# A change to a kernel

A Trainium2 kernel in raw Bass. Each change is traced through the code before it is run; then its result is given, and at the end why.

## The inputs

From the reference program:

~~~python
kernel_name = 'mk_cond_resid_d2_seqx_r2_655991'
_drawn_inputs = setup_inputs
def setup_inputs(seed: int=0):
    np.random.seed(seed)
    _w = jnp.asarray
    def _rec_inputs():
        import jax
        import jax.numpy as jnp
        _rk = jax.random.key(seed)
        x = -0.0003929 + 0.9999 * jax.random.normal(jax.random.fold_in(_rk, 1), (64, 128, 512), jnp.float32)
        _lenS = 128 - jax.random.randint(jax.random.fold_in(_rk, 7), (64,), 0, max(1, 128 // 4) + 1, jnp.int32)
        _lenS2 = 128 - jax.random.randint(jax.random.fold_in(_rk, 8), (64,), 0, max(1, 128 // 4) + 1, jnp.int32)
        itok_B_0_2 = jax.random.randint(jax.random.fold_in(_rk, 11), (64,), 0, 3, jnp.int32)
        itok_B_0_63 = jax.random.randint(jax.random.fold_in(_rk, 12), (64,), 0, 64, jnp.int32)
        return (x, itok_B_0_2, itok_B_0_63)
    x, itok_B_0_2, itok_B_0_63 = _rec_inputs()
    def _L0_cond_setup():
        import jax, jax.numpy as jnp
        import numpy as np
        NEG_INF = -1e+30
        key = jax.random.key(seed)
        k1, k2, k3, k4, k5 = jax.random.split(key, 5)
        B, S, D, A = (16, 512, 512, 128)
        hidden = jax.random.normal(k1, (B, S, D), dtype=jnp.float32)
        W1 = jax.random.normal(k2, (D, A), dtype=jnp.float32) / np.sqrt(D)
        b1 = jax.random.normal(k3, (A,), dtype=jnp.float32) * 0.01
        v = jax.random.normal(k4, (A,), dtype=jnp.float32) / np.sqrt(A)
        prompt_type_ids = jax.random.randint(k5, (B,), 0, 3, dtype=jnp.int32)
        return {'hidden': hidden, 'W1': W1, 'b1': b1, 'v': v, 'prompt_type_ids': prompt_type_ids}
    _L0_cond_all = _L0_cond_setup()
    _L0_cond_in = {k: v for k, v in _L0_cond_all.items() if k in ('W1', 'b1', 'v')}
    del _L0_cond_all
    def _L1_cond_setup():
        import jax, jax.numpy as jnp
        import numpy as np
        NUM_CATEGORIES = 64
        INPUT_DIM = 512
        HIDDEN_DIM = 512
        B = 128
        S = 64
        key = jax.random.key(seed)
        kx, kc, kw = jax.random.split(key, 3)
        x = jax.random.normal(kx, (B, S, INPUT_DIM), dtype=jnp.float32)
        cat_ids = jax.random.randint(kc, (B,), 0, NUM_CATEGORIES, dtype=jnp.int32)
        W = 0.02 * jax.random.normal(kw, (NUM_CATEGORIES, INPUT_DIM, HIDDEN_DIM), dtype=jnp.float32)
        b = jnp.zeros((NUM_CATEGORIES, HIDDEN_DIM), dtype=jnp.float32)
        return {'x': x, 'cat_ids': cat_ids, 'W': W, 'b': b}
    _L1_cond_all = _L1_cond_setup()
    _L1_cond_in = {k: v for k, v in _L1_cond_all.items() if k in ('W', 'b')}
    del _L1_cond_all
    return {'x': x, 'itok_B_0_2': itok_B_0_2, 'itok_B_0_63': itok_B_0_63, 'L0_cond_W1': _L0_cond_in['W1'], 'L0_cond_b1': _L0_cond_in['b1'], 'L0_cond_v': _L0_cond_in['v'], 'L1_cond_W': _L1_cond_in['W'], 'L1_cond_b': _L1_cond_in['b']}
def setup_inputs(seed=0):
    import zlib
    import numpy as np
    out = dict(_drawn_inputs(seed))
    spreads = {'L1_cond_b': (0.0, 0.1)}
    factors = {'L0_cond_W1': 4.115, 'L0_cond_b1': 8.0, 'L0_cond_v': 3.449}
    for name, (base, spread) in spreads.items():
        noise = np.random.default_rng([zlib.crc32(name.encode()), seed]).standard_normal(out[name].shape)
        drawn = base * np.exp(spread * noise) if base else spread * noise
        out[name] = jnp.asarray(drawn.astype(out[name].dtype))
    for name, factor in factors.items():
        out[name] = (out[name] * factor).astype(out[name].dtype)
    return out
~~~

## The kernel

This version passes the check below.

~~~python
from contextlib import ExitStack
import concourse.bass as bass
from concourse import mybir
ALU = mybir.AluOpType
ACT = mybir.ActivationFunctionType
AXIS_X = mybir.AxisListType.X
F32 = mybir.dt.float32
F32R = mybir.dt.float32r
BF16 = mybir.dt.bfloat16
I32 = mybir.dt.int32
MASKED = -1e30
def program(nc, x, types, cats, w1, b1, v, w, bias, out):
    B, S, D = x.shape
    A = w1.shape[1]
    C = w.shape[0]
    P = 128
    assert S == P and A == P and D % P == 0
    DC = D // P
    HALF = DC // 2
    G = 4
    TURN = 2 * G
    GROUPS = B // G
    TURNS = B // TURN
    NX, NW, NZ, NO, NB = TURN, 4, 2, 4, TURN
    ctx = ExitStack()
    with ctx:
        def sb(name, shape, dt):
            return ctx.enter_context(nc.sbuf_tensor(name, shape, dt))
        def bank(name):
            return ctx.enter_context(nc.psum_tensor(name, [P, 512], F32))
        def sem(name):
            return ctx.enter_context(nc.semaphore(name))
        x_sb = [sb(f"x_sb{i}", [P, D], F32) for i in range(NX)]
        z_sb = [sb(f"z_sb{i}", [P, D], F32) for i in range(NZ)]
        z_hi = [sb(f"z_hi{i}", [P, D], F32R) for i in range(NZ)]
        z_lo = [sb(f"z_lo{i}", [P, D], F32R) for i in range(NZ)]
        out_sb = [sb(f"out_sb{i}", [P, D], F32) for i in range(NO)]
        xT_hi = [sb(f"xT_hi{i}", [P, DC, G * S], F32R) for i in range(2)]
        xT_lo = [sb(f"xT_lo{i}", [P, DC, G * S], F32R) for i in range(2)]
        w_raw = [sb(f"w_raw{i}", [P, DC, D], F32) for i in range(NW)]
        w_hi = [sb(f"w_hi{i}", [P, DC, D], F32R) for i in range(2)]
        w_lo = [sb(f"w_lo{i}", [P, DC, D], F32R) for i in range(2)]
        bias_rows = [sb(f"bias_rows{i}", [2, D], F32R) for i in range(NB)]
        attn = sb("attn", [P, G * S], F32)
        probs = sb("probs", [P, G, S], F32)
        mix = sb("mix", [P, G, S], F32)
        mix_hi = [sb(f"mix_hi{i}", [P, G, S], F32R) for i in range(2)]
        mix_lo = [sb(f"mix_lo{i}", [P, G, S], F32R) for i in range(2)]
        neg_max = sb("neg_max", [P, G], F32)
        row_sum = sb("row_sum", [P, G], F32)
        row_div = sb("row_div", [P, G], F32)
        row_scale = sb("row_scale", [P, G], F32)
        w1_raw = sb("w1_raw", [P, DC, A], F32)
        w1_hi = sb("w1_hi", [P, DC, A], F32R)
        w1_lo = sb("w1_lo", [P, DC, A], F32R)
        b1_col = sb("b1_col", [P, 1], F32)
        v_col = sb("v_col", [P, 1], F32)
        v_wide = sb("v_wide", [P, P], F32)
        ident = sb("ident", [P, P], F32)
        ident_bf = sb("ident_bf", [P, P], BF16)
        penalty = sb("penalty", [P, 3, S], BF16)
        ones = sb("ones", [2, P], F32R)
        b_raw = sb("b_raw", [C, D], F32)
        b_hi = sb("b_hi", [C, D], F32R)
        b_lo = sb("b_lo", [C, D], F32R)
        cat_row = sb("cat_row", [1, B], I32)
        type_all = sb("type_all", [P, B], I32)
        is_prefix = sb("is_prefix", [P, B], F32)
        is_postfix = sb("is_postfix", [P, B], F32)
        type_tmp = sb("type_tmp", [P, B], F32)
        type_row = sb("type_row", [1, B], I32)
        row_i = sb("row_i", [P, 2], I32)
        row_f = sb("row_f", [P, 2], F32)
        seen = sb("seen", [P, B], F32)
        b_split = nc.dram_tensor("b_split", (C, 2, D), F32, kind="Internal").ap()
        ps_xT = [bank("ps_xT0"), bank("ps_xT1")]
        ps_mix = bank("ps_mix")
        ps_scores = bank("ps_scores")
        ps_xw = [bank("ps_xw0"), bank("ps_xw1")]
        ps_pz = [bank("ps_pz0"), bank("ps_pz1")]
        small_in = [sem(f"small_in{i}") for i in range(6)]
        x_in = [sem(f"x_in{i}") for i in range(NX)]
        w_in = [sem(f"w_in{i}") for i in range(NW)]
        bias_in = [sem(f"bias_in{i}") for i in range(NB)]
        out_stored = [sem(f"out_stored{i}") for i in range(NO)]
        b_split_stored = sem("b_split_stored")
        pool_step = sem("pool_step")
        consts_ready = sem("consts_ready")
        setup_step = sem("setup_step")
        b_hi_ready = sem("b_hi_ready")
        b_parts_ready = sem("b_parts_ready")
        w1_hi_ready = sem("w1_hi_ready")
        pe_consts_ready = sem("pe_consts_ready")
        xT_done = sem("xT_done")
        xT_hi_ready = sem("xT_hi_ready")
        xT_lo_ready = sem("xT_lo_ready")
        w_hi_ready = sem("w_hi_ready")
        w_lo_ready = sem("w_lo_ready")
        pre_done = sem("pre_done")
        attn_ready = sem("attn_ready")
        scores_done = sem("scores_done")
        neg_max_ready = sem("neg_max_ready")
        exp_ready = sem("exp_ready")
        div_ready = sem("div_ready")
        scale_ready = sem("scale_ready")
        probs_ready = sem("probs_ready")
        probsT_done = sem("probsT_done")
        mix_ready = sem("mix_ready")
        mix_hi_ready = sem("mix_hi_ready")
        mix_lo_ready = sem("mix_lo_ready")
        xw_done = sem("xw_done")
        z_ready = sem("z_ready")
        z_hi_ready = sem("z_hi_ready")
        z_lo_ready = sem("z_lo_ready")
        pz_done = sem("pz_done")
        out_ready = sem("out_ready")
        block = ctx.enter_context(nc.Block())
        def turns(eng, body):
            body(0, 0, True, False)
            with eng.Fori(1, TURNS - 1) as t:
                body(t, TURN * t, False, False)
            body(TURNS - 1, TURN * (TURNS - 1), False, True)
        @block.sync
        def _(sp):
            def load_x(n, slot):
                sp.dma_start(x_sb[slot][:], x[bass.ds(n, 1)].rearrange("a s d -> (a s) d"))\
                    .then_inc(x_in[slot], 16)
            def load_w(cat, slot):
                sp.dma_start(w_raw[slot][:], w[bass.ds(cat, 1)].rearrange("a (c p) h -> p (a c) h", p=P))\
                    .then_inc(w_in[slot], 16)
            def load_bias(cat, slot):
                sp.dma_start(bias_rows[slot][:].bitcast(F32), b_split[bass.ds(cat, 1)].rearrange("a t h -> (a t) h"))\
                    .then_inc(bias_in[slot], 16)
            sp.dma_start(cat_row[:], cats.rearrange("(a n) -> a n", a=1)).then_inc(small_in[0], 16)
            load_x(0, 0)
            sp.dma_start(w1_raw[:], w1.rearrange("(c p) a -> p c a", p=P)).then_inc(small_in[1], 16)
            load_x(1, 1)
            load_x(2, 2)
            load_x(3, 3)
            sp.dma_start(b1_col[:], b1.rearrange("(p a) -> p a", a=1)).then_inc(small_in[2], 16)
            sp.dma_start(v_col[:], v.rearrange("(p a) -> p a", a=1)).then_inc(small_in[3], 16)
            sp.dma_start(type_all[:], types.rearrange("(a n) -> a n", a=1).to_broadcast([P, B]))\
                .then_inc(small_in[4], 16)
            sp.dma_start(b_raw[:], bias).then_inc(small_in[5], 16)
            sp.wait_ge(small_in[0], 16)
            first_cats = [sp.value_load(cat_row[0:1, k:k + 1], min_val=0, max_val=C - 1) for k in range(NW)]
            load_w(first_cats[0], 0)
            load_x(4, 4)
            load_w(first_cats[1], 1)
            load_x(5, 5)
            load_x(6, 6)
            load_w(first_cats[2], 2)
            load_w(first_cats[3], 3)
            sp.wait_ge(b_parts_ready, 1)
            sp.dma_start(b_split[:, 0, :], b_hi[:].bitcast(F32)).then_inc(b_split_stored, 16)
            sp.dma_start(b_split[:, 1, :], b_lo[:].bitcast(F32)).then_inc(b_split_stored, 16)
            sp.wait_ge(b_split_stored, 32)
            for k in range(NW):
                load_bias(first_cats[k], k)
            def body(t, k0, first, last):
                for s in range(TURN):
                    k = k0 + s
                    if not (last and s + NW >= TURN):
                        cat = sp.value_load(cat_row[0:1, bass.ds(k + NW, 1)], min_val=0, max_val=C - 1)
                    if not first or s >= 2:
                        sp.wait_ge(out_ready, k - 1)
                        sp.dma_start(out[bass.ds(k - 2, 1)].rearrange("a s d -> (a s) d"),
                                     out_sb[(s - 2) % NO][:]).then_inc(out_stored[(s - 2) % NO], 16)
                    if not (last and s + NX - 1 >= TURN):
                        if not first or s >= 1:
                            sp.wait_ge(z_ready, k)
                        load_x(k + NX - 1, (s - 1) % NX)
                    if not (last and s + NW >= TURN):
                        sp.wait_ge(w_lo_ready, 2 * k + 2)
                        load_w(cat, s % NW)
                        load_bias(cat, (s + NW) % NB)
            turns(sp, body)
            for k in (B - 2, B - 1):
                sp.wait_ge(out_ready, k + 1)
                sp.dma_start(out[k], out_sb[k % NO][:]).then_inc(out_stored[k % NO], 16)
            for slot in range(NO):
                sp.wait_ge(out_stored[slot], 16 * (B // NO))
        @block.gpsimd
        def _(pool):
            nc.gpsimd.memset(ident[:], 0.0).then_inc(pool_step, 1)
            nc.gpsimd.memset(ident_bf[:], 0.0).then_inc(pool_step, 1)
            nc.gpsimd.memset(penalty[:], 0.0).then_inc(pool_step, 1)
            pool.wait_ge(pool_step, 3)
            nc.gpsimd.affine_select(out=ident[:], in_=ident[:], compare_op=ALU.not_equal, fill=1.0, base=0,
                                    pattern=[[-1, P]], channel_multiplier=1).then_inc(consts_ready, 1)
            nc.gpsimd.affine_select(out=ident_bf[:], in_=ident_bf[:], compare_op=ALU.not_equal, fill=1.0,
                                    base=0, pattern=[[-1, P]], channel_multiplier=1).then_inc(consts_ready, 1)
            nc.gpsimd.affine_select(out=penalty[:, 0, :], in_=penalty[:, 0, :], compare_op=ALU.is_ge,
                                    fill=MASKED, base=0, pattern=[[-1, S]], channel_multiplier=1)\
                .then_inc(consts_ready, 1)
            nc.gpsimd.affine_select(out=penalty[:, 1, :], in_=penalty[:, 1, :], compare_op=ALU.is_ge,
                                    fill=MASKED, base=0, pattern=[[1, S]], channel_multiplier=-1)\
                .then_inc(consts_ready, 1)
            nc.gpsimd.affine_select(out=penalty[:, 2, :], in_=penalty[:, 2, :], compare_op=ALU.not_equal,
                                    fill=MASKED, base=0, pattern=[[-1, S]], channel_multiplier=1)\
                .then_inc(consts_ready, 1)
            nc.gpsimd.iota(row_i[:, 0:1], pattern=[[0, 1]], base=2 - S, channel_multiplier=1)\
                .then_inc(consts_ready, 1)
            nc.gpsimd.iota(row_i[:, 1:2], pattern=[[0, 1]], base=1, channel_multiplier=-1)\
                .then_inc(consts_ready, 1)
        @block.scalar
        def _(act):
            def split_xT_hi(n, slot, q):
                act.wait_ge(xT_done, n + 1)
                nc.scalar.activation(xT_hi[q][:, :, slot * S:(slot + 1) * S],
                                     ps_xT[slot % 2][:].rearrange("p (c s) -> p c s", c=DC), ACT.Copy)\
                    .then_inc(xT_hi_ready, 1)
            def split_w_hi(raw, slot, half):
                h = slice(half * HALF, (half + 1) * HALF)
                nc.scalar.activation(w_hi[slot][:, h, :], w_raw[raw][:, h, :], ACT.Copy)\
                    .then_inc(w_hi_ready, 1)
            def tanh_group(g):
                act.wait_ge(pre_done, g + 1)
                nc.scalar.activation(attn[:], ps_mix[:], ACT.Tanh, bias=b1_col[:]).then_inc(attn_ready, 1)
            def exp_group(g):
                act.wait_ge(neg_max_ready, g + 1)
                for i in range(G):
                    last = nc.scalar.activation(probs[:, i, :], ps_scores[:, i * S:(i + 1) * S], ACT.Exp,
                                                bias=neg_max[:, i:i + 1], accum_out=row_sum[:, i:i + 1])
                last.then_inc(exp_ready, 1)
            def split_z_hi(k, s):
                act.wait_ge(z_ready, k + 1)
                nc.scalar.activation(z_hi[s % NZ][:], z_sb[s % NZ][:], ACT.Copy).then_inc(z_hi_ready, 1)
            def copy_out(k, s):
                act.wait_ge(pz_done, k + 1)
                nc.scalar.activation(out_sb[s % NO][:], ps_pz[s % 2][:], ACT.Copy).then_inc(out_ready, 1)
            act.wait_ge(small_in[1], 16)
            nc.scalar.activation(w1_hi[:], w1_raw[:], ACT.Copy).then_inc(w1_hi_ready, 1)
            for i in range(G):
                split_xT_hi(i, i, 0)
            act.wait_ge(small_in[2], 16)
            tanh_group(0)
            act.wait_ge(small_in[5], 16)
            nc.scalar.activation(b_hi[:], b_raw[:], ACT.Copy).then_inc(b_hi_ready, 1)
            act.wait_ge(w_in[0], 16)
            split_w_hi(0, 0, 0)
            split_w_hi(0, 0, 1)
            exp_group(0)
            def body(t, k0, first, last):
                for s in range(TURN):
                    k, b, q = k0 + s, s % G, s // G
                    nxt = k - b + G
                    g = 2 * t + q
                    no_next = last and q == 1
                    no_w = last and s == TURN - 1
                    if not no_w:
                        act.wait_ge(w_in[(s + 1) % NW], 16 * ((TURN // NW) * t + (s + 1) // NW + 1))
                        if not first or s >= 1:
                            act.wait_ge(xw_done, k)
                            act.wait_ge(w_lo_ready, 2 * k)
                        split_w_hi((s + 1) % NW, (s + 1) % 2, 0)
                    if b == 1:
                        act.wait_ge(mix_ready, g + 1)
                        if not first:
                            act.wait_ge(pz_done, k - 5)
                        nc.scalar.activation(mix_hi[q][:], mix[:], ACT.Copy).then_inc(mix_hi_ready, 1)
                    if b == 0 and not no_next:
                        if not first or q == 1:
                            act.wait_ge(xw_done, k)
                        split_xT_hi(nxt, 0, 1 - q)
                    if b == 1 and not no_next:
                        split_xT_hi(nxt + 2, 2, 1 - q)
                    if not first or s >= 1:
                        if not first or s >= 1 + NZ:
                            act.wait_ge(pz_done, k - 2)
                        split_z_hi(k - 1, (s - 1) % TURN)
                    if b == 3 and not no_next:
                        exp_group(g + 1)
                    if not first or s >= 2:
                        if not first or s >= 2 + NO:
                            act.wait_ge(out_stored[(s - 2) % NO],
                                        16 * ((TURN // NO) * t + (s - 2) // NO))
                        copy_out(k - 2, (s - 2) % TURN)
                    if b == 2 and not no_next:
                        tanh_group(g + 1)
                    if not no_w:
                        split_w_hi((s + 1) % NW, (s + 1) % 2, 1)
                    if b == 0 and not no_next:
                        split_xT_hi(nxt + 1, 1, 1 - q)
                    if b == 1 and not no_next:
                        split_xT_hi(nxt + 3, 3, 1 - q)
            turns(act, body)
            act.wait_ge(out_stored[(B - 2) % NO], 16 * (B // NO - 1))
            copy_out(B - 2, TURN - 2)
            split_z_hi(B - 1, TURN - 1)
            act.wait_ge(out_stored[(B - 1) % NO], 16 * (B // NO - 1))
            copy_out(B - 1, TURN - 1)
        @block.vector
        def _(dve):
            def split_xT_lo(n, slot, q):
                dve.wait_ge(xT_hi_ready, n + 1)
                part = slice(slot * S, (slot + 1) * S)
                nc.vector.tensor_tensor(xT_lo[q][:, :, part],
                                        ps_xT[slot % 2][:].rearrange("p (c s) -> p c s", c=DC),
                                        xT_hi[q][:, :, part].bitcast(F32), ALU.subtract)\
                    .then_inc(xT_lo_ready, 1)
            def split_w_lo(n, raw, slot, half):
                dve.wait_ge(w_hi_ready, 2 * n + half + 1)
                h = slice(half * HALF, (half + 1) * HALF)
                nc.vector.tensor_tensor(w_lo[slot][:, h, :], w_raw[raw][:, h, :],
                                        w_hi[slot][:, h, :].bitcast(F32), ALU.subtract)\
                    .then_inc(w_lo_ready, 1)
            def max_group(g):
                dve.wait_ge(scores_done, g + 1)
                nc.vector.tensor_reduce(neg_max[:], ps_scores[:].rearrange("p (b l) -> p b l", b=G),
                                        AXIS_X, ALU.max, negate=True).then_inc(neg_max_ready, 1)
            def scale_group(g):
                dve.wait_ge(exp_ready, g + 1)
                nc.vector.tensor_tensor(row_div[:], row_sum[:], seen[:, bass.ds(G * g, G)], ALU.mult)\
                    .then_inc(div_ready, 1)
                dve.wait_ge(div_ready, g + 1)
                nc.vector.reciprocal(row_scale[:], row_div[:]).then_inc(scale_ready, 1)
                dve.wait_ge(scale_ready, g + 1)
                nc.vector.tensor_tensor(probs[:], probs[:],
                                        row_scale[:].rearrange("p (b a) -> p b a", a=1).to_broadcast([P, G, S]),
                                        ALU.mult).then_inc(probs_ready, 1)
            def make_z(k, s):
                dve.wait_ge(xw_done, k + 1)
                nc.vector.tensor_tensor(z_sb[s % NZ][:], ps_xw[s % 2][:], x_sb[s % NX][:], ALU.add)\
                    .then_inc(z_ready, 1)
            def split_z_lo(k, s):
                dve.wait_ge(z_hi_ready, k + 1)
                nc.vector.tensor_tensor(z_lo[s % NZ][:], z_sb[s % NZ][:], z_hi[s % NZ][:].bitcast(F32),
                                        ALU.subtract).then_inc(z_lo_ready, 1)
            def make_mix(g):
                dve.wait_ge(probsT_done, g + 1)
                nc.vector.tensor_tensor(mix[:], ps_mix[:].rearrange("p (b j) -> p b j", b=G),
                                        ident[:].rearrange("p (a j) -> p a j", a=1).to_broadcast([P, G, S]),
                                        ALU.add).then_inc(mix_ready, 1)
            def split_mix_lo(g, q):
                dve.wait_ge(mix_hi_ready, g + 1)
                nc.vector.tensor_tensor(mix_lo[q][:], mix[:], mix_hi[q][:].bitcast(F32), ALU.subtract)\
                    .then_inc(mix_lo_ready, 1)
            nc.vector.memset(ones[:].bitcast(F32), 1.0).then_inc(pe_consts_ready, 1)
            dve.wait_ge(w1_hi_ready, 1)
            nc.vector.tensor_tensor(w1_lo[:], w1_raw[:], w1_hi[:].bitcast(F32), ALU.subtract)\
                .then_inc(pe_consts_ready, 1)
            for i in range(G):
                split_xT_lo(i, i, 0)
            dve.wait_ge(small_in[3], 16)
            nc.vector.tensor_copy(v_wide[:], v_col[:].to_broadcast([P, P])).then_inc(pe_consts_ready, 1)
            dve.wait_ge(small_in[4], 16)
            dve.wait_ge(consts_ready, 7)
            nc.vector.tensor_scalar(is_prefix[:], type_all[:], 0.0, None, ALU.is_equal).then_inc(setup_step, 1)
            nc.vector.tensor_scalar(is_postfix[:], type_all[:], 1.0, None, ALU.is_equal).then_inc(setup_step, 1)
            nc.vector.tensor_copy(row_f[:], row_i[:]).then_inc(setup_step, 1)
            dve.wait_ge(setup_step, 3)
            nc.vector.tensor_scalar(type_tmp[:], is_prefix[:], -2.0, 2.0, ALU.mult, ALU.add).then_inc(setup_step, 1)
            dve.wait_ge(setup_step, 4)
            nc.vector.tensor_tensor(type_row[:], type_tmp[0:1, :], is_postfix[0:1, :], ALU.subtract)\
                .then_inc(pe_consts_ready, 1)
            nc.vector.tensor_scalar(is_prefix[:], is_prefix[:], row_f[:, 0:1], float(S - 1), ALU.mult, ALU.add)\
                .then_inc(setup_step, 1)
            dve.wait_ge(setup_step, 5)
            nc.vector.scalar_tensor_tensor(seen[:], is_postfix[:], row_f[:, 1:2], is_prefix[:],
                                           ALU.mult, ALU.add).then_inc(setup_step, 1)
            dve.wait_ge(b_hi_ready, 1)
            nc.vector.tensor_tensor(b_lo[:], b_raw[:], b_hi[:].bitcast(F32), ALU.subtract)\
                .then_inc(b_parts_ready, 1)
            max_group(0)
            split_w_lo(0, 0, 0, 0)
            split_w_lo(0, 0, 0, 1)
            dve.wait_ge(setup_step, 6)
            scale_group(0)
            def body(t, k0, first, last):
                for s in range(TURN):
                    k, b, q = k0 + s, s % G, s // G
                    nxt = k - b + G
                    g = 2 * t + q
                    no_next = last and q == 1
                    no_w = last and s == TURN - 1
                    if not first or s >= 1:
                        make_z(k - 1, (s - 1) % TURN)
                    if b == 1:
                        make_mix(g)
                    if not no_w:
                        split_w_lo(k + 1, (s + 1) % NW, (s + 1) % 2, 0)
                    if b < 2 and not no_next:
                        split_xT_lo(nxt + 2 * b, 2 * b, 1 - q)
                    if b == 1:
                        split_mix_lo(g, q)
                    if not first or s >= 1:
                        split_z_lo(k - 1, (s - 1) % TURN)
                    if b == 3 and not no_next:
                        scale_group(g + 1)
                    if not no_w:
                        split_w_lo(k + 1, (s + 1) % NW, (s + 1) % 2, 1)
                    if b < 2 and not no_next:
                        split_xT_lo(nxt + 2 * b + 1, 2 * b + 1, 1 - q)
                    if b == 2 and not no_next:
                        max_group(g + 1)
            turns(dve, body)
            make_z(B - 1, TURN - 1)
            split_z_lo(B - 1, TURN - 1)
        @block.tensor
        def _(pe):
            def transpose_x(n, slot, uses, free):
                pe.wait_ge(x_in[uses[0]], uses[1])
                if free:
                    pe.wait_ge(xT_lo_ready, n - 1)
                for c in range(DC):
                    last = nc.tensor.transpose(ps_xT[slot % 2][:, c * S:(c + 1) * S],
                                               x_sb[uses[0]][:, c * P:(c + 1) * P], ident[:])
                last.then_inc(xT_done, 1)
            def hidden_group(g, q):
                pe.wait_ge(xT_lo_ready, G * g + G)
                passes = [(w1_hi, xT_hi), (w1_hi, xT_lo), (w1_lo, xT_hi)]
                for c in range(DC):
                    for i, (wp, xp) in enumerate(passes):
                        last = nc.tensor.matmul(ps_mix[:], wp[:, c, :], xp[q][:, c, :],
                                                start=(c == 0 and i == 0), stop=(c == DC - 1 and i == 2))
                last.then_inc(pre_done, 1)
            def scores_group(g):
                kinds = [pe.value_load(type_row[0:1, bass.ds(G * g + i, 1)], min_val=0, max_val=2)
                         for i in range(G)]
                pe.wait_ge(attn_ready, g + 1)
                nc.tensor.matmul(ps_scores[:], v_wide[:], attn[:], start=True, stop=False)
                for i in range(G):
                    last = nc.tensor.matmul(
                        ps_scores[:, i * S:(i + 1) * S], ident_bf[:],
                        penalty[:, bass.ds(kinds[i], 1), :].rearrange("p a l -> p (a l)"),
                        start=False, stop=(i == G - 1))
                last.then_inc(scores_done, 1)
            def xw_half(s, q, slot, half):
                y, ws = ps_xw[s % 2], s % 2
                for c in range(half * HALF, (half + 1) * HALF):
                    xs = slice(slot * S, (slot + 1) * S)
                    nc.tensor.matmul(y[:], xT_hi[q][:, c, xs], w_hi[ws][:, c, :], start=(c == 0), stop=False)
                    nc.tensor.matmul(y[:], xT_hi[q][:, c, xs], w_lo[ws][:, c, :], start=False, stop=False)
                    last = nc.tensor.matmul(y[:], xT_lo[q][:, c, xs], w_hi[ws][:, c, :],
                                            start=False, stop=(c == DC - 1))
                return last
            def pz(k, s, bias_count, first):
                q, b = s // G, s % G
                pe.wait_ge(bias_in[s % NB], bias_count)
                if not first:
                    pe.wait_ge(out_ready, k - 1)
                o, js = ps_pz[s % 2], slice(b, b + 1)
                mh = mix_hi[q][:, js, :].rearrange("p a j -> p (a j)")
                ml = mix_lo[q][:, js, :].rearrange("p a j -> p (a j)")
                nc.tensor.matmul(o[:], ones[:], bias_rows[s % NB][:], start=True, stop=False)
                pe.wait_ge(z_lo_ready, k + 1)
                nc.tensor.matmul(o[:], mh, z_hi[s % NZ][:], start=False, stop=False)
                nc.tensor.matmul(o[:], mh, z_lo[s % NZ][:], start=False, stop=False)
                nc.tensor.matmul(o[:], ml, z_hi[s % NZ][:], start=False, stop=True).then_inc(pz_done, 1)
            pe.wait_ge(consts_ready, 7)
            for i in range(G):
                transpose_x(i, i, (i, 16), i >= 2)
            pe.wait_ge(pe_consts_ready, 4)
            hidden_group(0, 0)
            scores_group(0)
            def body(t, k0, first, last):
                for s in range(TURN):
                    k, b, q = k0 + s, s % G, s // G
                    nxt = k - b + G
                    g = 2 * t + q
                    no_next = last and q == 1
                    def next_transpose(i):
                        slot_x = (G * (1 - q) + i) % NX
                        transpose_x(nxt + i, i, (slot_x, 16 * (t + q + 1)), True)
                    if b < 2 and not no_next:
                        next_transpose(2 * b)
                    if b == 2 and not no_next:
                        pe.wait_ge(mix_ready, g + 1)
                        hidden_group(g + 1, 1 - q)
                    if not first or s >= 2:
                        pe.wait_ge(z_ready, k - 1)
                    pe.wait_ge(w_lo_ready, 2 * k + 1)
                    xw_half(s, q, b, 0)
                    if b < 2 and not no_next:
                        next_transpose(2 * b + 1)
                    if b == 2 and not no_next:
                        pe.wait_ge(exp_ready, g + 1)
                        scores_group(g + 1)
                    pe.wait_ge(w_lo_ready, 2 * k + 2)
                    xw_half(s, q, b, 1).then_inc(xw_done, 1)
                    if b == 0:
                        pe.wait_ge(probs_ready, g + 1)
                        for i in range(G):
                            end = nc.tensor.transpose(ps_mix[:, i * S:(i + 1) * S], probs[:, i, :], ident[:])
                        end.then_inc(probsT_done, 1)
                    if b == 1:
                        pe.wait_ge(mix_lo_ready, g + 1)
                    if not first or s >= 1:
                        pz(k - 1, (s - 1) % TURN, 16 * (t if s == 0 else t + 1), first and s <= 2)
            turns(pe, body)
            pz(B - 1, TURN - 1, 16 * TURNS, False)
_INS = ["x", "itok_B_0_2", "itok_B_0_63", "L0_cond_W1", "L0_cond_b1", "L0_cond_v", "L1_cond_W", "L1_cond_b"]
def kernel(**inputs):
    import numpy as np
    import concourse.bacc as bacc
    from concourse.bass_utils import run_bass_kernel_spmd
    nc = bacc.Bacc("TRN2", target_bir_lowering=False, num_devices=1)
    arrays, args = {}, []
    for name in _INS:
        a = np.ascontiguousarray(inputs[name])
        arrays[f"in_{name}"] = a
        args.append(nc.dram_tensor(f"in_{name}", a.shape, mybir.dt.from_np(a.dtype), kind="ExternalInput").ap())
    out = nc.dram_tensor("out", arrays["in_x"].shape, F32, kind="ExternalOutput").ap()
    program(nc, *args, out)
    r = run_bass_kernel_spmd(nc, [arrays], core_ids=[0])
    return r.results[0]["out"]
~~~

## The check

Each version is built for the chip and then run in the instruction-level simulator with its race detector on. The run must end, and the outputs must be finite and agree with the reference within bounds. A version can fail by a data race, a semaphore race, a deadlock, NaN or inf, wrong values, a read of memory that it has not written, or a refusal by the build. The simulator fills memory that was never written with NaN and refuses most reads of bytes that still belong to an earlier tile. The race detector takes semaphore waits and drains, with what follows from them, as order. Queue order serves between TensorE's matmuls and transposes, except in the row-tile case below; on another engine it does not order a compute instruction's write after an earlier compute instruction's read, whatever the distance. It also counts as data races, when nothing orders them, two engines on one PSUM bank and 32-partition quadrant, reads included; two matmuls from different row tiles of one tiling mode into one bank and quadrant; and two Pool instructions in which different Q7 cores both read or both write the same 16 partitions, the cores being counted from each operand's start partition. A wait on an engine's compute instruction covers its earlier compute instructions. Most reads of SBUF or PSUM bytes last written under another tensor's name are refused, padding included.

## Change 1, to the kernel above

~~~diff
--- before.py
+++ after.py
@@ -21,7 +21,7 @@
     TURN = 2 * G
     GROUPS = B // G
     TURNS = B // TURN
-    NX, NW, NZ, NO, NB = TURN, 4, 2, 4, TURN
+    NX, NW, NZ, NO, NB = TURN, 4, 2, 2, TURN
     ctx = ExitStack()
     with ctx:
         def sb(name, shape, dt):
@@ -38,8 +38,8 @@
         xT_hi = [sb(f"xT_hi{i}", [P, DC, G * S], F32R) for i in range(2)]
         xT_lo = [sb(f"xT_lo{i}", [P, DC, G * S], F32R) for i in range(2)]
         w_raw = [sb(f"w_raw{i}", [P, DC, D], F32) for i in range(NW)]
-        w_hi = [sb(f"w_hi{i}", [P, DC, D], F32R) for i in range(2)]
-        w_lo = [sb(f"w_lo{i}", [P, DC, D], F32R) for i in range(2)]
+        w_hi = [sb(f"w_hi{i}", [P, DC, D], F32R) for i in range(NW)]
+        w_lo = [sb(f"w_lo{i}", [P, DC, D], F32R) for i in range(NW)]
         bias_rows = [sb(f"bias_rows{i}", [2, D], F32R) for i in range(NB)]
         attn = sb("attn", [P, G * S], F32)
         probs = sb("probs", [P, G, S], F32)
@@ -133,49 +133,57 @@
                     .then_inc(bias_in[slot], 16)
             sp.dma_start(cat_row[:], cats.rearrange("(a n) -> a n", a=1)).then_inc(small_in[0], 16)
             load_x(0, 0)
-            sp.dma_start(w1_raw[:], w1.rearrange("(c p) a -> p c a", p=P)).then_inc(small_in[1], 16)
             load_x(1, 1)
             load_x(2, 2)
             load_x(3, 3)
+            sp.dma_start(w1_raw[:], w1.rearrange("(c p) a -> p c a", p=P)).then_inc(small_in[1], 16)
+            sp.wait_ge(small_in[0], 16)
+            first_cats = [sp.value_load(cat_row[0:1, k:k + 1], min_val=0, max_val=C - 1) for k in range(NW + 2)]
+            load_w(first_cats[0], 0)
             sp.dma_start(b1_col[:], b1.rearrange("(p a) -> p a", a=1)).then_inc(small_in[2], 16)
             sp.dma_start(v_col[:], v.rearrange("(p a) -> p a", a=1)).then_inc(small_in[3], 16)
             sp.dma_start(type_all[:], types.rearrange("(a n) -> a n", a=1).to_broadcast([P, B]))\
                 .then_inc(small_in[4], 16)
+            load_w(first_cats[1], 1)
             sp.dma_start(b_raw[:], bias).then_inc(small_in[5], 16)
-            sp.wait_ge(small_in[0], 16)
-            first_cats = [sp.value_load(cat_row[0:1, k:k + 1], min_val=0, max_val=C - 1) for k in range(NW)]
-            load_w(first_cats[0], 0)
             load_x(4, 4)
-            load_w(first_cats[1], 1)
             load_x(5, 5)
+            load_w(first_cats[2], 2)
             load_x(6, 6)
-            load_w(first_cats[2], 2)
             load_w(first_cats[3], 3)
             sp.wait_ge(b_parts_ready, 1)
             sp.dma_start(b_split[:, 0, :], b_hi[:].bitcast(F32)).then_inc(b_split_stored, 16)
             sp.dma_start(b_split[:, 1, :], b_lo[:].bitcast(F32)).then_inc(b_split_stored, 16)
+            for k in range(2):
+                sp.wait_ge(w_lo_ready, 2 * k + 2)
+                load_w(first_cats[NW + k], k)
             sp.wait_ge(b_split_stored, 32)
-            for k in range(NW):
+            for k in range(G):
                 load_bias(first_cats[k], k)
             def body(t, k0, first, last):
                 for s in range(TURN):
                     k = k0 + s
-                    if not (last and s + NW >= TURN):
-                        cat = sp.value_load(cat_row[0:1, bass.ds(k + NW, 1)], min_val=0, max_val=C - 1)
-                    if not first or s >= 2:
-                        sp.wait_ge(out_ready, k - 1)
-                        sp.dma_start(out[bass.ds(k - 2, 1)].rearrange("a s d -> (a s) d"),
-                                     out_sb[(s - 2) % NO][:]).then_inc(out_stored[(s - 2) % NO], 16)
+                    has_w = not (last and s + NW + 2 >= TURN)
+                    has_bias = not (last and s + G >= TURN)
+                    if has_w:
+                        w_cat = sp.value_load(cat_row[0:1, bass.ds(k + NW + 2, 1)], min_val=0, max_val=C - 1)
+                    if has_bias:
+                        bias_cat = sp.value_load(cat_row[0:1, bass.ds(k + G, 1)], min_val=0, max_val=C - 1)
                     if not (last and s + NX - 1 >= TURN):
                         if not first or s >= 1:
                             sp.wait_ge(z_ready, k)
                         load_x(k + NX - 1, (s - 1) % NX)
-                    if not (last and s + NW >= TURN):
-                        sp.wait_ge(w_lo_ready, 2 * k + 2)
-                        load_w(cat, s % NW)
-                        load_bias(cat, (s + NW) % NB)
+                    if not first or s >= 3:
+                        sp.wait_ge(out_ready, k - 2)
+                        sp.dma_start(out[bass.ds(k - 3, 1)].rearrange("a s d -> (a s) d"),
+                                     out_sb[(s - 3) % NO][:]).then_inc(out_stored[(s - 3) % NO], 16)
+                    if has_bias:
+                        load_bias(bias_cat, (s + G) % NB)
+                    if has_w:
+                        sp.wait_ge(w_lo_ready, 2 * k + 6)
+                        load_w(w_cat, (s + 2) % NW)
             turns(sp, body)
-            for k in (B - 2, B - 1):
+            for k in range(B - 3, B):
                 sp.wait_ge(out_ready, k + 1)
                 sp.dma_start(out[k], out_sb[k % NO][:]).then_inc(out_stored[k % NO], 16)
             for slot in range(NO):
@@ -210,9 +218,9 @@
                 nc.scalar.activation(xT_hi[q][:, :, slot * S:(slot + 1) * S],
                                      ps_xT[slot % 2][:].rearrange("p (c s) -> p c s", c=DC), ACT.Copy)\
                     .then_inc(xT_hi_ready, 1)
-            def split_w_hi(raw, slot, half):
+            def split_w_hi(slot, half):
                 h = slice(half * HALF, (half + 1) * HALF)
-                nc.scalar.activation(w_hi[slot][:, h, :], w_raw[raw][:, h, :], ACT.Copy)\
+                nc.scalar.activation(w_hi[slot][:, h, :], w_raw[slot][:, h, :], ACT.Copy)\
                     .then_inc(w_hi_ready, 1)
             def tanh_group(g):
                 act.wait_ge(pre_done, g + 1)
@@ -229,67 +237,67 @@
             def copy_out(k, s):
                 act.wait_ge(pz_done, k + 1)
                 nc.scalar.activation(out_sb[s % NO][:], ps_pz[s % 2][:], ACT.Copy).then_inc(out_ready, 1)
+            for i in range(G):
+                split_xT_hi(i, i, 0)
             act.wait_ge(small_in[1], 16)
             nc.scalar.activation(w1_hi[:], w1_raw[:], ACT.Copy).then_inc(w1_hi_ready, 1)
-            for i in range(G):
-                split_xT_hi(i, i, 0)
+            act.wait_ge(w_in[0], 16)
+            split_w_hi(0, 0)
+            split_w_hi(0, 1)
             act.wait_ge(small_in[2], 16)
             tanh_group(0)
+            act.wait_ge(w_in[1], 16)
+            split_w_hi(1, 0)
+            split_w_hi(1, 1)
             act.wait_ge(small_in[5], 16)
             nc.scalar.activation(b_hi[:], b_raw[:], ACT.Copy).then_inc(b_hi_ready, 1)
-            act.wait_ge(w_in[0], 16)
-            split_w_hi(0, 0, 0)
-            split_w_hi(0, 0, 1)
-            exp_group(0)
             def body(t, k0, first, last):
                 for s in range(TURN):
                     k, b, q = k0 + s, s % G, s // G
                     nxt = k - b + G
                     g = 2 * t + q
-                    no_next = last and q == 1
-                    no_w = last and s == TURN - 1
-                    if not no_w:
-                        act.wait_ge(w_in[(s + 1) % NW], 16 * ((TURN // NW) * t + (s + 1) // NW + 1))
-                        if not first or s >= 1:
-                            act.wait_ge(xw_done, k)
-                            act.wait_ge(w_lo_ready, 2 * k)
-                        split_w_hi((s + 1) % NW, (s + 1) % 2, 0)
-                    if b == 1:
-                        act.wait_ge(mix_ready, g + 1)
-                        if not first:
-                            act.wait_ge(pz_done, k - 5)
-                        nc.scalar.activation(mix_hi[q][:], mix[:], ACT.Copy).then_inc(mix_hi_ready, 1)
-                    if b == 0 and not no_next:
+                    has_next = not (last and q == 1)
+                    has_w = not (last and s + 2 >= TURN)
+                    if b == 3 and has_next:
+                        tanh_group(g + 1)
+                    if has_w:
+                        act.wait_ge(w_in[(s + 2) % NW], 16 * ((TURN // NW) * t + (s + 2) // NW + 1))
+                        if not first or s >= 2:
+                            act.wait_ge(xw_done, k - 1)
+                        split_w_hi((s + 2) % NW, 0)
+                    if b == 0:
+                        exp_group(g)
+                    if b == 0 and has_next:
                         if not first or q == 1:
                             act.wait_ge(xw_done, k)
                         split_xT_hi(nxt, 0, 1 - q)
-                    if b == 1 and not no_next:
+                    if b == 1 and has_next:
                         split_xT_hi(nxt + 2, 2, 1 - q)
+                    if b == 2:
+                        act.wait_ge(mix_ready, g + 1)
+                        if not first:
+                            act.wait_ge(pz_done, k - 6)
+                        nc.scalar.activation(mix_hi[q][:], mix[:], ACT.Copy).then_inc(mix_hi_ready, 1)
                     if not first or s >= 1:
                         if not first or s >= 1 + NZ:
                             act.wait_ge(pz_done, k - 2)
                         split_z_hi(k - 1, (s - 1) % TURN)
-                    if b == 3 and not no_next:
-                        exp_group(g + 1)
-                    if not first or s >= 2:
-                        if not first or s >= 2 + NO:
-                            act.wait_ge(out_stored[(s - 2) % NO],
-                                        16 * ((TURN // NO) * t + (s - 2) // NO))
-                        copy_out(k - 2, (s - 2) % TURN)
-                    if b == 2 and not no_next:
-                        tanh_group(g + 1)
-                    if not no_w:
-                        split_w_hi((s + 1) % NW, (s + 1) % 2, 1)
-                    if b == 0 and not no_next:
+                    if not first or s >= 3:
+                        if not first or s >= 3 + NO:
+                            act.wait_ge(out_stored[(s - 3) % NO],
+                                        16 * ((TURN // NO) * t + (s - 3) // NO))
+                        copy_out(k - 3, (s - 3) % TURN)
+                    if has_w:
+                        split_w_hi((s + 2) % NW, 1)
+                    if b == 0 and has_next:
                         split_xT_hi(nxt + 1, 1, 1 - q)
-                    if b == 1 and not no_next:
+                    if b == 1 and has_next:
                         split_xT_hi(nxt + 3, 3, 1 - q)
             turns(act, body)
-            act.wait_ge(out_stored[(B - 2) % NO], 16 * (B // NO - 1))
-            copy_out(B - 2, TURN - 2)
             split_z_hi(B - 1, TURN - 1)
-            act.wait_ge(out_stored[(B - 1) % NO], 16 * (B // NO - 1))
-            copy_out(B - 1, TURN - 1)
+            for k in range(B - 3, B):
+                act.wait_ge(out_stored[k % NO], 16 * (k // NO))
+                copy_out(k, k % TURN)
         @block.vector
         def _(dve):
             def split_xT_lo(n, slot, q):
@@ -299,10 +307,10 @@
                                         ps_xT[slot % 2][:].rearrange("p (c s) -> p c s", c=DC),
                                         xT_hi[q][:, :, part].bitcast(F32), ALU.subtract)\
                     .then_inc(xT_lo_ready, 1)
-            def split_w_lo(n, raw, slot, half):
+            def split_w_lo(n, slot, half):
                 dve.wait_ge(w_hi_ready, 2 * n + half + 1)
                 h = slice(half * HALF, (half + 1) * HALF)
-                nc.vector.tensor_tensor(w_lo[slot][:, h, :], w_raw[raw][:, h, :],
+                nc.vector.tensor_tensor(w_lo[slot][:, h, :], w_raw[slot][:, h, :],
                                         w_hi[slot][:, h, :].bitcast(F32), ALU.subtract)\
                     .then_inc(w_lo_ready, 1)
             def max_group(g):
@@ -337,13 +345,15 @@
                 nc.vector.tensor_tensor(mix_lo[q][:], mix[:], mix_hi[q][:].bitcast(F32), ALU.subtract)\
                     .then_inc(mix_lo_ready, 1)
             nc.vector.memset(ones[:].bitcast(F32), 1.0).then_inc(pe_consts_ready, 1)
+            for i in range(G):
+                split_xT_lo(i, i, 0)
             dve.wait_ge(w1_hi_ready, 1)
             nc.vector.tensor_tensor(w1_lo[:], w1_raw[:], w1_hi[:].bitcast(F32), ALU.subtract)\
                 .then_inc(pe_consts_ready, 1)
-            for i in range(G):
-                split_xT_lo(i, i, 0)
             dve.wait_ge(small_in[3], 16)
             nc.vector.tensor_copy(v_wide[:], v_col[:].to_broadcast([P, P])).then_inc(pe_consts_ready, 1)
+            split_w_lo(0, 0, 0)
+            split_w_lo(0, 0, 1)
             dve.wait_ge(small_in[4], 16)
             dve.wait_ge(consts_ready, 7)
             nc.vector.tensor_scalar(is_prefix[:], type_all[:], 0.0, None, ALU.is_equal).then_inc(setup_step, 1)
@@ -359,40 +369,43 @@
             dve.wait_ge(setup_step, 5)
             nc.vector.scalar_tensor_tensor(seen[:], is_postfix[:], row_f[:, 1:2], is_prefix[:],
                                            ALU.mult, ALU.add).then_inc(setup_step, 1)
+            split_w_lo(1, 1, 0)
+            split_w_lo(1, 1, 1)
             dve.wait_ge(b_hi_ready, 1)
             nc.vector.tensor_tensor(b_lo[:], b_raw[:], b_hi[:].bitcast(F32), ALU.subtract)\
                 .then_inc(b_parts_ready, 1)
             max_group(0)
-            split_w_lo(0, 0, 0, 0)
-            split_w_lo(0, 0, 0, 1)
             dve.wait_ge(setup_step, 6)
-            scale_group(0)
             def body(t, k0, first, last):
                 for s in range(TURN):
                     k, b, q = k0 + s, s % G, s // G
                     nxt = k - b + G
                     g = 2 * t + q
-                    no_next = last and q == 1
-                    no_w = last and s == TURN - 1
+                    has_next = not (last and q == 1)
+                    has_w = not (last and s + 2 >= TURN)
                     if not first or s >= 1:
                         make_z(k - 1, (s - 1) % TURN)
-                    if b == 1:
+                    if b == 1 and has_next:
+                        split_xT_lo(nxt + 1, 1, 1 - q)
+                    if b == 2 and has_next:
+                        split_xT_lo(nxt + 3, 3, 1 - q)
+                    if b == 2:
                         make_mix(g)
-                    if not no_w:
-                        split_w_lo(k + 1, (s + 1) % NW, (s + 1) % 2, 0)
-                    if b < 2 and not no_next:
-                        split_xT_lo(nxt + 2 * b, 2 * b, 1 - q)
-                    if b == 1:
+                    if has_w:
+                        split_w_lo(k + 2, (s + 2) % NW, 0)
+                    if b == 0:
+                        scale_group(g)
+                    if b == 0 and has_next:
+                        split_xT_lo(nxt, 0, 1 - q)
+                    if b == 1 and has_next:
+                        split_xT_lo(nxt + 2, 2, 1 - q)
+                    if b == 2:
                         split_mix_lo(g, q)
                     if not first or s >= 1:
                         split_z_lo(k - 1, (s - 1) % TURN)
-                    if b == 3 and not no_next:
-                        scale_group(g + 1)
-                    if not no_w:
-                        split_w_lo(k + 1, (s + 1) % NW, (s + 1) % 2, 1)
-                    if b < 2 and not no_next:
-                        split_xT_lo(nxt + 2 * b + 1, 2 * b + 1, 1 - q)
-                    if b == 2 and not no_next:
+                    if has_w:
+                        split_w_lo(k + 2, (s + 2) % NW, 1)
+                    if b == 3 and has_next:
                         max_group(g + 1)
             turns(dve, body)
             make_z(B - 1, TURN - 1)
@@ -427,7 +440,7 @@
                         start=False, stop=(i == G - 1))
                 last.then_inc(scores_done, 1)
             def xw_half(s, q, slot, half):
-                y, ws = ps_xw[s % 2], s % 2
+                y, ws = ps_xw[s % 2], s % NW
                 for c in range(half * HALF, (half + 1) * HALF):
                     xs = slice(slot * S, (slot + 1) * S)
                     nc.tensor.matmul(y[:], xT_hi[q][:, c, xs], w_hi[ws][:, c, :], start=(c == 0), stop=False)
@@ -459,37 +472,38 @@
                     k, b, q = k0 + s, s % G, s // G
                     nxt = k - b + G
                     g = 2 * t + q
-                    no_next = last and q == 1
+                    has_next = not (last and q == 1)
                     def next_transpose(i):
                         slot_x = (G * (1 - q) + i) % NX
                         transpose_x(nxt + i, i, (slot_x, 16 * (t + q + 1)), True)
-                    if b < 2 and not no_next:
+                    if b < 2 and has_next:
                         next_transpose(2 * b)
-                    if b == 2 and not no_next:
-                        pe.wait_ge(mix_ready, g + 1)
-                        hidden_group(g + 1, 1 - q)
                     if not first or s >= 2:
                         pe.wait_ge(z_ready, k - 1)
                     pe.wait_ge(w_lo_ready, 2 * k + 1)
                     xw_half(s, q, b, 0)
-                    if b < 2 and not no_next:
+                    if b < 2 and has_next:
                         next_transpose(2 * b + 1)
-                    if b == 2 and not no_next:
+                    if b == 2 and has_next:
+                        pe.wait_ge(mix_ready, g + 1)
+                        hidden_group(g + 1, 1 - q)
+                    if b == 3 and has_next:
                         pe.wait_ge(exp_ready, g + 1)
                         scores_group(g + 1)
                     pe.wait_ge(w_lo_ready, 2 * k + 2)
                     xw_half(s, q, b, 1).then_inc(xw_done, 1)
-                    if b == 0:
+                    if b == 1:
                         pe.wait_ge(probs_ready, g + 1)
                         for i in range(G):
                             end = nc.tensor.transpose(ps_mix[:, i * S:(i + 1) * S], probs[:, i, :], ident[:])
                         end.then_inc(probsT_done, 1)
-                    if b == 1:
+                    if b == 2:
                         pe.wait_ge(mix_lo_ready, g + 1)
-                    if not first or s >= 1:
-                        pz(k - 1, (s - 1) % TURN, 16 * (t if s == 0 else t + 1), first and s <= 2)
+                    if not first or s >= 2:
+                        pz(k - 2, (s - 2) % TURN, 16 * (t if s < 2 else t + 1), first and s <= 3)
             turns(pe, body)
-            pz(B - 1, TURN - 1, 16 * TURNS, False)
+            for k in (B - 2, B - 1):
+                pz(k, k % TURN, 16 * TURNS, False)
 _INS = ["x", "itok_B_0_2", "itok_B_0_63", "L0_cond_W1", "L0_cond_b1", "L0_cond_v", "L1_cond_W", "L1_cond_b"]
 def kernel(**inputs):
     import numpy as np
~~~

### Trace

1. Hunks in order.
- NO 4→2: `out_sb`, `out_stored` have two slots.
- `w_hi`, `w_lo`: 2→NW=4 slots.
- sync: w1 load later, six `first_cats`, prefetch of w for k=4,5 after `w_lo_ready`; body loads w for k+6, bias for k+4, stores k-3; tail stores three.
- scalar: w split two ahead, exp at b==0, mix_hi at b==2, tanh at b==3, copy_out of k-3, new tail.
- vector: xT_lo, w_lo, scale, mix and max moved.
- tensor: `ws = s % NW`, hidden inside b==2, scores at b==3, probs transposes at b==1, pz of k-2, two in the tail.

2. SBUF space, bytes per partition. x_sb 8×2048=16384; z_sb, z_hi, z_lo 6×2048=12288; out_sb 2×2048=4096; xT 4×8192=32768; w_raw 4×8192=32768; w_hi, w_lo 8×8192=65536; bias_rows 8×2048=16384. Sum 180224. attn, probs, mix 3×2048=6144; mix_hi/lo 4×2048=8192; w1 three ×2048=6144; v_wide 512, ident 512, ident_bf 256, penalty 768, ones 512; b_raw/hi/lo 6144; cat_row, type_all, is_prefix, is_postfix, type_tmp, type_row, seen 7×256=1792; the small ones about 88. Sum 180224+20480+2560+6144+1792+88=211288. The limit is about 208 KiB, about 212,800. Margin about 1,500 bytes. Padding of small tensors to 32 bytes (neg_max, row_sum, row_div, row_scale, b1_col, v_col, row_i, row_f) gives 256 at most, leaving over 1,200. It fits.

3. Setup, Pe: transposes 0,1 need x_in only; transpose 2 waits `xT_lo_ready` ≥1. Scalar does xT_hi 0..3 first and vector xT_lo 0..3 after the memset. No cycle. `pe_consts_ready` 4: memset, w1_lo, v_wide, type_row. Vector has `split_w_lo(0..)` before type_row; it needs w_hi_ready 1,2, from scalar before `tanh_group(0)`. Scalar's splits of w0 need w_in[0]: loaded by sync before any blocking wait. Then type_row, then `split_w_lo(1,..)` needs w_hi_ready 3,4, which scalar issues after tanh_group(0), needing pre_done 1, needing pe_consts_ready 4, already given by type_row. Closed. b_hi follows, then b_lo, b_parts_ready, then `max_group(0)` needs scores 0, needing attn_ready 1. Closed.

4. Sync setup: load_w(4,0) waits w_lo_ready 2, load_w(5,1) waits 4; both come before the body. w_raw[0] was read by scalar split (w_hi_ready 2, waited by vector before w_lo) and vector; wait covers both. Sems w_in[0] at 32 then. Is w_in[0] waited at 16 before the second load's increment? Scalar waits w_in[0] 16 before w_hi; the second load comes after w_lo 2, which follows. Ordered.

5. Body w loads: at s loads k+6 into slot (s+2)%4, after w_lo_ready 2k+6, which is tile k+2's both halves (2(k+2)+2). Tile k+2 is in slot (s+2)%4. Good. Last turn: has_w when s+6<8, loads up to 63. cat index bound: turn 6, k=55, 61. fine. Bias at k+4 into slot (s+4)%8; previous user is tile k-4, whose pz must be finished. Sync at s has waited out_ready k-2 (tile k-3 copied out), which implies pz_done k-2, and so tile k-4's. For s=4 in the first turn slot is 0, user tile 0: wait out_ready 2 covers. Bias for s=0..3 of turn 0 goes to 4..7, unused. pz first wait count: tile k-2, slot (s-2)%8, count 16*(t if s<2 else t+1). For s<2, t: tile 8t-2 is in turn t-1, count 16t. Right. The bias_in semaphore being incremented for the next while an earlier wait stands: the next load follows out_ready, closed.

6. x loads: k+7 into (s-1)%8, after z_ready k, tile k-1 z made. Transposes of tile k-1 on PE also read x_sb; z of it follows xw_done k, later than its transposes. Closed.

7. Store of tile k-3: out_ready k-2. Slot (s-3)%2; in the first turn s≥3, and copy_out slot is s%NO with s'=(s-3)%8, same parity. Tail: k=61,62,63, `out_sb[k % NO]`. Final count 16*32=512 per slot: total 64/2=32. Good. Scalar wait before copy_out of tile k-3: earlier stores on that slot before m=k-3 number m//2 = 4t+(s-3)//2. For s=0,t=1: m=5, (−3)//2=−2, 4−2=2: 5//2=2. Good. First turn: s≥5, m=2, count 1. Good. Tail 16*(k//2): k=61 → 480. m=61, slot 1: earlier 1,3..59 = 30. Good.
Does sync's ordering deadlock? Store m-2 must be issued before copy m. Scalar at k copies k-3, needing store of k-5, sync issued at body k-2, which follows sync's w wait at k-3: w_lo_ready 2k, tile k-1's; already given. Also load_x at k-2 waits z_ready k-2. Fine.
For the tail: store 61 after the body; copy 62 needs store 60, issued at body k=63. Copy 63 needs store 61, which is issued after out_ready 62. Good.

8. w_hi reuse on scalar: at k, tile k+2 into slot (s+2)%4, previous tile k-2; waits xw_done k-1 (tile k-2). First turn s≥2. Good. The old `w_lo_ready` wait was removed: vector reads w_hi[k-2] in split_w_lo for tile k-2. xw_done k-1 follows PE's wait w_lo_ready 2(k-2)+2, so vector's read finished. Closed. Vector writes w_lo tile k+2 after w_hi_ready 2k+5, which comes after scalar's xw_done k-1. Closed. w_in count at s: tile k+2: 16*(2t+(s+2)//4+1): for s=2, t=0, tile 4: 32. Right. Does w_in tick up early? Next load at same slot follows w_lo. Closed.

9. xT_hi writes: at b==0, xT_hi[1-q] slot 0 of the next group; scalar waits xw_done k, all of the previous group, xw done. hidden_group of the group that used buffer 1-q preceded too. xT_lo read of it by vector earlier, implied through hidden's wait. For first, q==0: buffer 1 is fresh. ps_xT bank: scalar split waits xT_done; transpose waits xT_lo_ready n-1, i.e. tile n-2 done by vector, which follows scalar's read of it. Good.

10. xT deadlock trace within group. PE b=0: T(nxt), half0, T(nxt+1), half1 → xw_done k+1. T(nxt) needs lo nxt-1; at previous b==2 vector made split_xT_lo(3), needs `xT_lo_ready` n-1=nxt-1, which means tiles up to nxt-2. Fine. T(nxt+1) waits tiles to nxt-1, done. PE b=1 start: T(nxt+2) waits xT_lo_ready nxt+1: split_xT_lo(nxt,0), vector at b=0 after scale_group(g). That needs exp_group(g), scalar at b=0, before split_xT_hi. Exp needs neg_max_ready g+1: max at setup or b==3. Max needs scores(g) done, PE b==3 between halves. Then T(nxt+3) at b=1 waits nxt+2: split_xT_lo(nxt+1) by vector at b=1 after make_z(k-1), which needs xw_done k, done by b=0 PE. Scalar's split hi nxt+1 at end of b=0: before it `split_z_hi(k-1)` needs z_ready k, vector b=0 start; pz_done k-2, tile k-3; copy_out(k-3) needs pz_done k-2. PE at k-1 does pz of k-3. Good. Scalar at b=0 split_z_hi(k-1) → fine.

11. pz on PE at k: tile k-2, needs z_lo_ready k-1, vector at k-1; out_ready k-3: `pe.wait_ge(out_ready, k-1)` with k→k-2 = k-3, i.e. tile k-4 copied, scalar at k-1. Parity bank ps_pz correct. `first and s<=3` gives tiles 0,1 free. Scalar at k-1 copy (k-4) needs pz_done k-3, PE at k-2. Before it, scalar at k-1 b may be 2: mix_ready, needs vector b=2 make_mix(g), needs probsT_done from PE b==1 after xw. Take k with b=3 on PE: pz tile k-2, out_ready from scalar b=2 → fine, PE b=1 done. PE b=2: needs mix_ready g+1 in the middle (hidden): vector b=2 start: make_z(k-1) needs xw_done k; `split_xT_lo(nxt+3)` needs scalar hi at end of b=1; make_mix. Scalar b=1 end requires: w_in for k+2, xw_done, splits, split_xT_hi(nxt+2) needs xT_done: PE b=1 begin. split_z_hi needs pz_done k-2 at b=1, PE previous. Fine.
Hidden at b=2 waits `xT_lo_ready G*(g+1)+4`: nxt+3 split before make_mix. Fine. PE b=2 then w_lo_ready 2k+2, earlier done. `mix_lo_ready g+1` after: vector split_mix_lo needs mix_hi_ready, scalar b=2: split_w_hi for k+2 waits w_in and xw_done k-1; mix_hi wait pz_done k-6. Vector between: split_w_lo(k+2, half 0) fine. 

12. w_in progress: scalar at k waits tile k+2's load; sync loads tile k+2 at body k-4, waiting w_lo_ready 2(k-4)+6=2k-2, tile k-2. Sync at k-4 also waits z_ready k-4, out_ready k-6. All earlier. Fine.

13. ps_mix sharing: hidden writes at b=2 after mix_ready (vector read done). tanh reads at b==3. probs transposes overwrite ps_mix at next b==1: wait probs_ready g+1, chain exp(g)←neg_max←scores←attn_ready(g). Tanh done. The next hidden after mix_ready. Bank conflicts: none.

14. ps_scores: scores(g+1) at b=3 waits exp_ready g+1: exp of group g. Exp reads done; max read precedes. attn: tanh(g+1) writes attn; previous matmul by scores(g) read it. Scalar had waited neg_max_ready g+1 for exp(g) earlier, implying scores_done. Fine. PE b=3 scores needs attn_ready, scalar b=3 first action tanh, needs pre_done. Scalar end of b=2: split_z_hi(k-1) needs pz_done k-2, tile k-3; at b=2 PE k-1. copy_out similarly. Fine. PE b=3 mid waits; scalar reaches b=3 without needing PE b=3. Vector max at end b=3. Good.

15. probs: exp(g+1) at b=0 writes probs; PE transposes of group g read probs at b=1, then mix_ready. Scalar waited mix_ready g+1 at b=2. Closed. `row_sum` write at exp(g+1) versus vector's read in scale(g): implied by probs_ready→mix_ready. neg_max written by max(g+1) at b=3 vs scalar exp(g) read: vector waited exp_ready. Good.

16. mix: make_mix(g+1) overwrites mix; scalar's mix_hi(g) read: vector waited mix_hi_ready g+1. Vector's own read by split_mix_lo(g) versus later write needs more than queue order: it is followed by PE wait mix_lo_ready at b=2, then probsT_done of g+1, waited. Closed.
mix_hi[q] rewrite at group g, previous use group g-2, tiles k-b-8..k-b-5. At b=2 the last is k-7, pz_done k-6 required. Right. mix_lo[q] follows mix_hi_ready. In turn 0 both buffers are fresh. Vector's read of mix_hi[q] for g-2 is implied by pz.

17. Does pz use mix too early? PE at b=1 runs pz tile k-2 of the previous group: mix_lo ready. At b=2 pz tile k-2 with b=0 of this group: after mix_lo_ready. `q,b=s//G` from (s-2)%8 right. Turn 0 s=2 good.

18. z buffers: z_sb[s%2] tile k-1 written by make_z at k; old tile k-3 readers: scalar split_z_hi(k-3) and vector split_z_lo(k-3). Vector waited z_hi_ready k-2. Its own read of z_sb by split_z_lo(k-3) at step k-2: make_z(k-1) waits xw_done k. PE at step k-1 issues xw of tile k-1, after pz at k-1... order: PE step k-1 comes after step k-2's pz of tile k-4 only, needing z_lo_ready k-3. The tile k-3 pz (z_lo_ready k-2) is issued at step k-1 after xw_done increment k. So xw_done k does not imply z_lo_ready k-2 by that route.

19. Other route for z_sb WAR on vector: make_z(k-1) also needs completion of its own tile k-3 low split, done in step k-2. Between: vector steps k-2 end to k start. xw_done k from PE follows w_lo_ready 2(k-1)+2=2k, tile k-1's low half. That is split_w_lo(k-1, half 1), issued at vector step k-3, before split_z_lo(k-3) in step k-2. PE also waits z_ready (k-1)-1=k-2, tile k-3, make_z issued at step k-2's start, before split_z_lo(k-3). So not enough. Vector's own waits in between: step k-2: after split_z_lo, split_w_lo half 1 waits w_hi_ready of scalar. Step k-1: make_z(k-2) waits xw_done k-1; split_w_lo(k+1,0) waits w_hi_ready 2k+3; scalar there waited xw_done k-2. split_z_lo(k-2) waits z_hi_ready k-1; scalar before split_z_hi(k-2) waited pz_done (k-1)-2=k-3, tile k-4. That gives z_lo_ready k-3 only. Scalar's copy_out(k-4) at k-1 gives pz_done k-3 too.

20. Group-dependent routes could still order some steps. Take make_z(2) at k=3 in turn 0, writing z_sb[0] after split_z_lo(0), issued at step 1. Waits before it: step 1 split_w_lo(3,1): w_hi_ready 8, no z_lo. Step 2: make_z(1) xw_done 2; split_xT_lo(7,3): xT_hi_ready 8, PE transpose 7 issued at step 1; make_mix(0): probsT_done 1, at PE step 1 end after w_lo/probs_ready 1 and xT_lo_ready up to 6. xT_lo_ready n-1=6: split_xT_lo(nxt+1=5), before split_z_lo(0) at step 1, but is count 6 item tile 5; transposes wait no more. split_xT_lo(6) (count 7) also precedes split_z_lo(0). Step 2 split_mix_lo: mix_hi_ready 1, scalar waited mix_ready 1, and make_mix is a vector instruction after split_z_lo(0). A wait on an engine's compute instruction covers its earlier compute instructions, so ordered here; step 3 is saved. Also hidden waits xT_lo_ready 8.

21. Take k=5 (b=1): make_z(4) writes z_sb[0]; old reader split_z_lo(2), step 3. After it: split_w_lo(5,1) and max_group(1), step 3. Step 4 vector: make_z(3), split_w_lo(6,0), scale_group(1): waits exp_ready 2, and scalar exp waited neg_max_ready 2, max_group(1), a later vector instruction. Ordered. Also its div_ready waits on its own instructions. k=4 (b=0): make_z(3) vs split_z_lo(1), step 2. After it: step 3 make_z(2), then split_z_lo(2) waits z_hi_ready 3, scalar waited z_ready 3, which make_z(2) incremented, and make_z(2) comes after split_z_lo(1). That route is general: z_hi_ready k-1 at step k-1 implies z_ready k-1, make_z(k-2), issued after split_z_lo(k-3). So make_z(k-1) is always ordered.

22. z_hi[s%2] by scalar tile k-1: readers PE pz k-3 (pz_done k-2 waited) and vector. z_lo writes follow z_hi_ready. Closed. out_sb write waits stored; ps_pz write after out_ready. ps_xw: PE half 0 waits z_ready k-1, tile k-2 read. Tail: PE pz 62 waits out_ready 61; scalar tail runs split_z_hi(63) first, with z_hi[1] old tile 61: last body step waited pz_done only 61 (k-2=61, tile 60). The tail `split_z_hi(B - 1, ...)` has no pz_done 62 wait of its own before it.

23. Does anything order tile 61's pz before split_z_hi(63)? It waits z_ready 64: make_z(63) after xw_done 64. PE step 63: xw_done 64 is incremented, then pz(61) is issued. So pz(61) comes after the signal. Scalar's last body waits: split_z_hi(62) pz_done 61; copy_out(60) pz_done 61. Nothing reaches 62. In the old kernel, pz(62) was at step 63 and tile 61's at step 62, before xw_done 64, which ordered it. Now scalar writes z_hi[1] while PE's pz(61) reads z_hi[1]. split_z_lo(63) follows: z_lo[1] is written too without order against pz(61).

24. Outcome: unordered write after read on z_hi[1], flagged by the detector on vector clocks whatever the timing. Values might survive or not, but the race is certain. No deadlock in the tail: pz 62, 63 need out_ready 61, 62, given by copies 60 (body) and 61. Build looks legal; space fits. The forecast is a data race in the epilogue between `split_z_hi(B - 1, TURN - 1)` and the last body step's `pz(k - 2, ...)`.

Verdict before the run: it fails with a data race (chance of passing: 6 in 100).

### Result

The version failed with a data race.

~~~text
RaceCondition: Single-core race (core 0)
WRITE(z_hi1) without proper synchronization with prior op READ(z_hi1) which is PE instruction #1608, but this WRITE is only synchronized with PE instructions through #1604.
Prior Instruction I-3195 :  PE Matmult out=[dt.float32@ps_pz1_set:[[512, 128], [1, 512]]] in=[dt.float32r@z_hi1_set:[[512, 128], [1, 512]], dt.float32r@mix_lo1_set+128:[[512, 128], [1, 128]]] start_tensor_calc=False stop_tensor_calc=True tile_size=(128, 128) tile_position=(0, 0)  update:S[pz_done]++1
Current Instruction I-1422 : ACT Activation wait:S[z_ready]>=64 out=[dt.float32r@z_hi1_set:[[512, 128], [1, 512]]] in=[dt.float32@z_sb1_set:[[512, 128], [1, 512]], 0, 1, 0] func=ActivationFunctionType.Copy  update:S[z_hi_ready]++1
~~~

## Trying a fix

Steps 22 and 23 found it: I-1422 is the tail's `split_z_hi(B - 1, TURN - 1)` with `z_ready` 64, and PE #1608 is the last matmul of tile 61's `pz`, reading `z_hi1`. Missing is a scalar wait for `pz_done` 62, which also orders the `z_lo[1]` write.

~~~diff
--- before.py
+++ after.py
@@ -295,4 +295,5 @@
                         split_xT_hi(nxt + 3, 3, 1 - q)
             turns(act, body)
+            act.wait_ge(pz_done, B - 2)
             split_z_hi(B - 1, TURN - 1)
             for k in range(B - 3, B):
~~~

Count 62 is tile 61's `pz`, so its reads of `z_hi[1]` and `z_lo[1]` end before tile 63's writes. That `pz` needs `out_ready` 60 and `z_lo_ready` 62, both given by step 62, so no cycle forms. No space is added. A later `pz_done` increment comes after the counted ones on the same engine. The remaining risk is a fault elsewhere that this race hid; the other buffers check out on recount. Chance of passing: 90 in 100.

The patched version passed the check.

The patched version passed, which confirms the cause and the forecast; it was not run on a chip. The patch cures the fault: scalar now waits for tile 61's `pz` before writing `z_hi[1]`. It gives up only the overlap of that last split with `pz(61)`. Running the tail split after `copy_out(B - 2, ...)`, which waits for `pz_done` 63, would also order it, more strictly than needed.

## Why change 1 failed

The deciding rule is in the Trainium skill's architecture overview: engines run in parallel, and only semaphores order them. An increment says nothing of what its engine issues later. In the first kernel `pz(k - 1, ...)` put tile 61 in step 62, ahead of `xw_done` 64, and the tail ran `copy_out(B - 2, ...)` before the split. On a chip the order is missing too, and `pz(61)` could read tile 63's values; whether timing would expose it is not run.

The trace in hindsight. The trace's forecast was right. Steps 22 and 23 decided it, and the message confirms both. Step 3 is loose in two places, without effect on the verdict: sync does wait for `small_in[0]` before `load_w(first_cats[0], 0)`, though only on its own load, and TensorE waits for `consts_ready` 7 before transposes 0 and 1, not for `x_in` only. The open doubt on `z_sb` in steps 18 to 20 was closed in step 21 by `z_hi_ready` k-1, which implies `z_ready` k-1; the patched version keeps that code and agrees. The second unordered write named in step 23, `z_lo[1]`, is ordered in the patched version, because its chain now starts after `pz_done` 62. The patched version is also consistent with the space sum of step 2 and the deadlock checks.

To carry over. When a pipeline stage is moved one step later, recheck the tail for every buffer it reads: a producer's semaphore does not cover what its engine issues after the increment, and the loop's explicit slot-free wait must be repeated in the epilogue unless another wait already implies it.
